# A change to a kernel

A Trainium2 kernel in raw Bass. Each change is traced through the code before it is run; then its result is given, and at the end why.

## The inputs

From the reference program:

~~~python
kernel_name = 'mk_conv_preact_d2_conv_nhwc256_f69d02'
~~~

The reference program's inputs, by name, type and shape:

~~~text
x: float32 [8, 64, 64, 256]
L0_conv_dw_w: float32 [3, 3, 1, 256]
L0_conv_dw_b: float32 [256]
L0_conv_om_w: float32 [256, 864]
L0_conv_om_b: float32 [864]
L0_conv_vp_w: float32 [256, 256]
L0_conv_vp_b: float32 [256]
L0_conv_op_w: float32 [256, 256]
L1_conv_kernel: float32 [3, 3, 256, 256]
L1_conv_bias: float32 [256]
~~~

## The kernel

This version passes the check below. Parts that the changes do not touch are left out, as marked.

~~~python
from contextlib import ExitStack
import concourse.bass as bass
import numpy as np
from concourse import mybir
F32 = mybir.dt.float32
BF16 = mybir.dt.bfloat16
ALU = mybir.AluOpType
ACT = mybir.ActivationFunctionType
AX_X = mybir.AxisListType.X
P = 128
H = W = 64
HW = H * W
C = 256
CH = C // P
G, GC = 32, 8
TAPS = 9
Q = P // G
QR = H // Q
SR = 4
STEPS = QR // SR
TOK = SR * W
WR = SR + 4
# ... lines 23 to 34 stand in the diff
    if not isinstance(value, int) or value > 0:
        eng.wait_ge(sem, value)
def bg_before(n, j):
    return n * BG_IMG + (0 if j == 0 else j * (DW_UNITS + V_UNITS) + V_UNITS)
def row_groups(j):
    return [0, 1] if j == 0 else [j + 1]
def shares(count, part, parts):
    return range(count * part // parts, count * (part + 1) // parts)
def layer0_stats(nc, x, consts, tables, NI):
    with ExitStack() as ctx:
        sb = lambda name, shape, dt=F32: ctx.enter_context(nc.sbuf_tensor(name, shape, dt))
        sem = lambda name: ctx.enter_context(nc.semaphore(name))
# ... lines 47 to 53 left out
        with nc.Block() as block:
            @block.sync
            def _(sp):
                def image(n):
                    for h in range(CH):
                        at_least(sp, half_summed[h], n)
                        src = x[bass.ds(n, 1)].rearrange("n (h p) t -> (n h) p t", p=P)
                        sp.dma_start(xt[:, h, :], src[h]).then_inc(x_loaded[h], 16)
# ... lines 62 to 65 left out
            def _(dve):
                def image(n):
                    for h in range(CH):
                        dve.wait_ge(x_loaded[h], (n + 1) * 16)
                        if h == 0:
                            at_least(dve, kept, n)
                        for i in range(HW // 512):
                            last = nc.vector.bn_stats(bs[:, h, i, :], xt[:, h, 512 * i:512 * i + 512])
                        last.then_inc(half_summed[h], 1)
                    for h in range(CH):
                        dve.wait_ge(half_summed[h], n + 1)
                    nc.vector.tensor_scalar(bs_all[:, bass.ds(n, 1), :].rearrange("p n s -> p (n s)"),
                                            bs[:, :, :, :].rearrange("p h i s -> p (h i s)"), 1.0, None,
                                            ALU.mult).then_inc(kept, 1)
# ... lines 80 to 89 left out
def group_tables(nc, mv, consts, tables, NI, u):
    NS = NI * CH
    with ExitStack() as ctx:
        sb = lambda name, shape, dt=F32: ctx.enter_context(nc.sbuf_tensor(name, shape, dt))
        sem = lambda name: ctx.enter_context(nc.semaphore(name))
        mean = sb(u + "mean", [P, NS])
        var = sb(u + "var", [P, NS])
        ps = ctx.enter_context(nc.psum_tensor(u + "ps", [P, 2, 512], F32))
# ... lines 98 to 140 left out
def layer0(nc, x, zeros, w_dram, x2, consts, tables, mv2, reach, NI):
    with ExitStack() as ctx:
        sb = lambda name, shape, dt=F32: ctx.enter_context(nc.sbuf_tensor(name, shape, dt))
        psum = lambda name, shape: ctx.enter_context(nc.psum_tensor(name, shape, F32))
        sem = lambda name: ctx.enter_context(nc.semaphore(name))
        win = sb("win", [P, CH, Q, WR, W])
        xdw = sb("xdw", [P, CH, Q, TOK])
        val = sb("val", [P, GC, VR, VW])
        hat = sb("hat", [P, 2, 2, 3, TOK])
        msk = sb("msk", [P, 2, TOK])
        over = sb("over", [P, 2, TOK], BF16)
# ... lines 152 to 168 stand in the diff
        vpb = sb("vpb", [P, GC])
        mv_now = sb("mv_now", [P, CH, 2])
        gn = sb("gn", [P, 2, 2, CH])
        bs2 = sb("bs2", [P, CH, STEPS * 2, 6])
# ... lines 173 to 182 stand in the diff
        mwy_done, prod_done, wadd_done = sem("mwy_done"), sem("prod_done"), sem("wadd_done")
        pv_full, add_done, add_out = sem("pv_full"), sem("add_done"), sem("add_out")
        vadd_done = sem("vadd_done")
        acc_sent, xres_loaded = sem("acc_sent"), sem("xres_loaded")
        pj_full, pj_added, stats2 = sem("pj_full"), sem("pj_added"), sem("stats2")
# ... lines 188 to 194 stand in the diff
            if NI > 2:
                with eng.Fori(1, NI - 1) as n:
                    for j in range(STEPS):
                        step(n, j, False, False)
            for j in range(STEPS):
                step(NI - 1, j, False, j == STEPS - 1)
        def following(n, j):
            return (n, j + 1) if j < STEPS - 1 else (n + 1, 0)
        def previous(n, j):
            return (n, j - 1) if j > 0 else (n - 1, STEPS - 1)
        x_v = x.rearrange("n (h p) (r w) -> n p h r w", p=P, w=W)
        x2_v = x2.rearrange("n (h p) (r w) -> n p h r w", p=P, w=W)
        def image(v, n):
            return v[n] if isinstance(n, int) else v[bass.ds(n, 1)].rearrange("n p h r w -> p (n h) r w")
        def window_edge(q, j):
            lo = QR * q + SR * j - 2
            return max(0, -lo), WR - max(0, lo + WR - H)
# ... lines 212 to 235 stand in the diff
                    sp.wait_ge(vadd_done, (SHIFTS) * (s + 1))
                    sp.wait_ge(add_out, s + 1)
                    for q in range(Q):
                        for h in range(CH):
                            g0 = G * q + h * (G // CH)
                            sp.dma_start(acc_t[:, h, q * TOK:(q + 1) * TOK], acc[g0:g0 + G // CH, :, :])\
                                .then_inc(acc_sent, 16)
                    for q in range(Q):
                        r0 = QR * q + SR * j
                        sp.dma_start(xres[:, :, q, :].rearrange("p h (r w) -> p h r w", w=W),
                                     image(x_v, n)[:, :, r0:r0 + SR, :]).then_inc(xres_loaded, 16)
                def store_x2(n, j):
                    s = STEPS * n + j
                    sp.wait_ge(stats2, 4 * (s + 1))
                    for q in range(Q):
                        r0 = QR * q + SR * j
                        sp.dma_start(image(x2_v, n)[:, :, r0:r0 + SR, :],
# ... lines 253 to 265 stand in the diff
                send_acc(NI - 1, STEPS - 1)
                store_x2(NI - 1, STEPS - 1)
# ... lines 268 to 276 stand in the diff
                def normalise(n, j):
# ... lines 278 to 299 stand in the diff
                def keep_values(n, j, part, parts):
                    s = STEPS * n + j
                    if part == 0 and (not isinstance(s, int) or s > 2):
                        act.wait_ge(vadd_done, SHIFTS * (s - 2))
                    for i in shares(V_UNITS * len(row_groups(j)), part, parts):
                            g, cp, par = row_groups(j)[i // V_UNITS], i % V_UNITS, i % 2
                            unit = bg_before(n, j) + i
                            act.wait_ge(bg_full, unit + 1)
                            for c in (2 * cp, 2 * cp + 1):
                                src = ps_bg[:, par, (c % 2) * TOK:(c % 2 + 1) * TOK].rearrange("p (r w) -> p r w", w=W)
                                parts = [(0, P, 0, SR)]
                                if g == 0:
                                    parts = [(0, G, 2, SR), (G, 2 * G, 0, SR), (2 * G, P, 0, SR)]
                                elif g == STEPS:
                                    parts = [(0, 2 * G, 0, SR), (2 * G, 3 * G, 0, SR), (3 * G, P, 0, 2)]
                                for p0, p1, r0, r1 in parts:
                                    last = nc.scalar.activation(
                                        val[p0:p1, c, SR * g + r0:SR * g + r1, 2:2 + W], src[p0:p1, r0:r1, :],
                                        ACT.Identity, bias=vpb[p0:p1, c:c + 1])
                            last.then_inc(bg_free, 1)
                def hats(n, j, k):
# ... lines 321 to 324 left out
                    nc.scalar.activation(msk[:, par, :], ps_m[:, 0, :], ACT.Identity,
                                         bias=omb[:, 18 + k:19 + k]).then_inc(msk_free, 1)
                    for a in range(2):
                        d, b, nb = ps_xy[:, par, a, :], omb[:, 2 * k + a:2 * k + a + 1], nomb[:, 2 * k + a:2 * k + a + 1]
                        nc.scalar.activation(hat[:, par, a, 1, :], d, ACT.Abs, bias=b).then_inc(abs_done, 1)
                    for a in range(2):
                        d, b, nb = ps_xy[:, par, a, :], omb[:, 2 * k + a:2 * k + a + 1], nomb[:, 2 * k + a:2 * k + a + 1]
                        nc.scalar.activation(hat[:, par, a, 0, :], d, ACT.Relu, bias=nb, scale=-1.0)
                        last = nc.scalar.activation(hat[:, par, a, 2, :], d, ACT.Relu, bias=b)
                    last.then_inc(om_free, 1)
# ... lines 335 to 337 left out
                    nc.scalar.activation(over[:, :, :], hat[:, par, :, 1, :], ACT.Relu, bias=consts["minus1"][:, 0:1],
                                         accum_out=over_sum[:, j % 2, k:k + 1]).then_inc(w0_done, 1)
                    act.wait_ge(w0_done, t + 1)
                    nc.scalar.activation(hat[:, par, :, 1, :], hat[:, par, :, 1, :], ACT.Copy, bias=1.0,
                                         scale=-1.0).then_inc(hat_full, 1)
                def summed(n, j):
# ... lines 344 to 354 stand in the diff
                    if not last:
                        n1, j1 = following(n, j)
                        normalise(n1, j1)
                    for k in range(2, TAPS):
# ... lines 359 to 366 stand in the diff
                steps_of_images(act, step, None)
# ... lines 368 to 390 stand in the diff
                    r0 = 0 if g == 0 else SR
# ... lines 392 to 398 stand in the diff
                                                  vpw[:, h, c, :], win[:, h, q, r0:r0 + SR, :],
                                                  start=h == 0, stop=h == CH - 1)
                    if ci == 1:
                        mm.then_inc(bg_full, 1)
                def offsets(n, j, k, part=None):
                    t = (STEPS * n + j) * TAPS + k
                    par = (j + k) % 2
                    for i in range(3) if part is None else [part]:
                        if i == 0:
                            if k == 0:
                                pe.wait_ge(bg_free, bg_before(*following(n, j)))
                            at_least(pe, om_free, t - 1)
                        comp = (2 * k, 2 * k + 1, 18 + k)[i]
                        dst = (ps_xy[:, par, 0, :], ps_xy[:, par, 1, :], ps_m[:, 0, :])[i]
                        if i == 2:
                            at_least(pe, msk_free, t)
                        for h in range(CH):
                            for q in range(Q):
                                mm = nc.tensor.matmul(dst[G * q:G * q + G, :], omw[:, h, comp, :], xdw[:, h, q, :],
# ... lines 418 to 431 stand in the diff
                    for i in shares(V_UNITS * len(row_groups(j)), part, parts):
# ... lines 433 to 444 stand in the diff
                        offsets(n, j, k)
                        if not last:
                            all_values(*following(n, j), k - 2, TAPS - 2)
                    if not last:
# ... lines 449 to 465 stand in the diff
                for i in range(AHEAD):
# ... lines 467 to 473 stand in the diff
            @block.vector
# ... lines 475 to 485 stand in the diff
                    at_least(dve, pv_full, SHIFTS * s)
                    def mask_rows(k):
                        t, par = TAPS * s + k, (j + k) % 2
                        dve.wait_ge(hat_full, t + 1)
                        nc.vector.tensor_tensor(mwy[:, par, :, :], hat[:, par, 1, :, :],
                                                msk[:, par, :].unsqueeze(1).to_broadcast([P, 3, TOK]), ALU.mult)\
                            .then_inc(mwy_done, 1)
                    def product(dst, k, rect):
# ... lines 494 to 496 left out
                        return nc.vector.tensor_tensor(
                            dst, hat[:, par, 0, c:d, :].unsqueeze(1).to_broadcast(shape),
                            mwy[:, par, a:b, :].unsqueeze(2).to_broadcast(shape), ALU.mult)
                    mask_rows(0)
                    for k in range(TAPS):
                        t = TAPS * s + k
# ... lines 503 to 508 stand in the diff
                            product(prod[:, a:b, c:d, :], k, (a, b, c, d))
                        for a, b, c, d in new:
                            ins = product(ws[:, ky + a:ky + b, kx + c:kx + d, :], k, (a, b, c, d))
                        ins.then_inc(prod_done, 1)
                        if k + 1 < TAPS:
                            mask_rows(k + 1)
# ... lines 515 to 520 left out
                    dve.wait_ge(wadd_done, (TAPS - 1) * (s + 1))
                def sample(n, j, first):
                    s = STEPS * n + j
                    dve.wait_ge(bg_free, bg_before(*following(n, j)))
# ... lines 525 to 533 left out
                    def add(uv):
                        a = acc[:, C_PE:GC, :]
                        dve.wait_ge(pv_full, SHIFTS * s + uv + 1)
# ... lines 537 to 539 left out
                        else:
                            dve.wait_ge(vadd_done, SHIFTS * s + uv)
                            ins = nc.vector.tensor_tensor(a, a, p, ALU.add)
                        ins.then_inc(vadd_done, 1)
                    multiply(0)
                    for uv in range(SHIFTS):
# ... lines 546 to 557 stand in the diff
                    if u == 0:
# ... lines 559 to 565 stand in the diff
                    for u in range(4):
                        oh, tb = u // 2, u % 2
                        nc.vector.bn_stats(bs2[:, oh, 2 * j + tb, :], xres[:, oh, 2 * tb:2 * tb + 2, :].rearrange("p q t -> p (q t)"))\
                            .then_inc(stats2, 1)
                def aggregate(n):
                    for h in range(CH):
                        nc.vector.bn_aggr(mv_now[:, h, :], bs2[:, h, :, :]).then_inc(aggr2, 1)
                    dve.wait_ge(aggr2, CH * (n + 1))
                    nc.vector.tensor_scalar(mv2[:, bass.ds(n, 1), :, :].rearrange("p n h s -> p (n h s)"),
                                            mv_now[:, :, :].rearrange("p h s -> p (h s)"), 1.0, None,
                                            ALU.mult).then_inc(mv_kept, 1)
# ... lines 577 to 596 left out
def layer0_any_offset(nc, x, w_dram, x2, consts, tables, mv2, reach, NI):
# ... lines 598 to 600 left out
    CT = 512
    with ExitStack() as ctx:
        sb = lambda name, shape, dt=F32: ctx.enter_context(nc.sbuf_tensor(name, shape, dt))
        sem = lambda name: ctx.enter_context(nc.semaphore(name))
        xi = sb("g_x", [P, CH, HW])
        xpad = sb("g_xpad", [P, CH, H + 2, W + 2])
        xdw = sb("g_xdw", [P, CH, HW])
# ... lines 608 to 613 left out
        acc = sb("g_acc", [P, GC, TOK])
# ... lines 615 to 623 left out
        omw = sb("g_omw", [P, CH, 27, G])
        vpw = sb("g_vpw", [P, CH, C])
        opw = sb("g_opw", [P, CH, C])
        dww = sb("g_dww", [P, CH, TAPS])
        dwb = sb("g_dwb", [P, CH])
        omb = sb("g_omb", [P, 27])
# ... lines 630 to 632 left out
        ps = ctx.enter_context(nc.psum_tensor("g_ps", [P, 8, CT], F32))
# ... lines 634 to 656 left out
        gn_kept, chain, kept_dma = sem("g_gn_kept"), sem("g_chain"), sem("g_kept_dma")
# ... lines 658 to 660 left out
        x_v = x.rearrange("n (h p) t -> n p h t", p=P)
# ... lines 662 to 665 left out
        with nc.Block() as block:
            @block.sync
            def _(sp):
                with sp.If(sp.value_load(flag[0:1, 0:1], min_val=0, max_val=1) > 0):
                    for dst, name in ((dww, "dww"), (dwb, "dwb"), (omw, "omw"), (omb, "omb"), (vpw, "vpw_c"),
                                      (vpb, "vpb_c"), (opw, "opw")):
                        sp.dma_start(dst[:], w_dram[name]).then_inc(s_weights, 16)
# ... lines 673 to 679 left out
                    sp.wait_ge(s_zeroed, 16 * CH * -(-PADH // (GC * SR)))
                    with sp.Fori(0, NI) as n:
                        sp.dma_start(xi[:, :, :], of_image(x_v, n)).then_inc(x_in, 16)
# ... lines 683 to 688 left out
                        with sp.Fori(0, STEPS) as j:
                            with sp.Fori(0, 2 * R + 1) as u:
                                take(sp, rows_used, 1)
                                for q in range(Q):
                                    sp.dma_start(rows[G * q:G * q + G, :, :, :],
                                                 vpad_g[:, :, bass.ds(j * SR + u + QR * q, SR), :]).then_inc(rows_in, 16)
# ... lines 695 to 702 left out
                            for q in range(Q):
                                sp.dma_start(xres[:, :, q, :],
                                             of_image(x_v, n)[:, :, bass.ds(j * TOK + QR * W * q, TOK)]).then_inc(xres_in, 16)
# ... lines 706 to 714 left out
            def _(act):
                with act.If(act.value_load(flag[0:1, 0:1], min_val=0, max_val=1) > 0):
                    act.wait_ge(s_weights, 16 * 7)
                    take(act, x_free, 1)
                    with act.Fori(0, NI) as n:
                        nc.scalar.activation(gn[:, :, :], tables[:, 0:2, bass.ds(n * CH, CH)], ACT.Copy).then_inc(gn_kept, 1)
                        take(act, gn_kept, 1)
                        take(act, x_in, 16)
                        for h in range(CH):
# ... lines 724 to 726 left out
                            last.then_inc(x_normed_v, 1)
# ... lines 728 to 730 left out
                        for u in range(CH * HW // CT):
                            h, t = u % CH, u // CH
                            take(act, v_bank, 1)
                            nc.scalar.activation(xi[:, h, CT * t:CT * t + CT], ps[:, 0, :], ACT.Identity,
                                                 bias=vpb[:, h:h + 1]).then_inc(chain_a, 1)
# ... lines 736 to 861 left out
def layer1(nc, x2, w_dram, out, consts, tables, NI):
    CT = HW // 8
# ... lines 864 to 867 left out
    with ExitStack() as ctx:
        sb = lambda name, shape, dt=F32: ctx.enter_context(nc.sbuf_tensor(name, shape, dt))
        sem = lambda name: ctx.enter_context(nc.semaphore(name))
# ... lines 871 to 881 left out
        bias = sb("c_bias", [P, CH])
        scale = sb("c_scale", [P, CH])
        gn = sb("c_gn", [P, 2, 2, CH])
        gn_kept = sem("c_gn_kept")
        ps_c = [ctx.enter_context(nc.psum_tensor(f"ps_c{i}", [P, 8, W], F32)) for i in range(BANKS)]
        ps_b = [ctx.enter_context(nc.psum_tensor(f"ps_b{i}", [P, 8, W], F32)) for i in range(2)]
        ps_alpha = ctx.enter_context(nc.psum_tensor("ps_alpha", [P, 512], F32))
# ... lines 889 to 897 left out
        QUARTERS = 4
# ... lines 899 to 913 left out
        with nc.Block() as block:
# ... lines 915 to 921 left out
                def image(n, b, last):
                    for i in range(QUARTERS):
                        sp.wait_ge(added, UNITS * n + UNITS // QUARTERS * (i + 1))
                        at = slice(HW // QUARTERS * i, HW // QUARTERS * (i + 1))
                        sp.dma_start(of_image(out_v, n)[:, :, at], xb[:, b, :, at]).then_inc(stored, 16)
                    if isinstance(n, int) and n + 2 >= NI:
                        return
                    sp.wait_ge(stored, 16 * QUARTERS * (n + 1))
                    sp.dma_start(xb[:, b, :, :], of_image(x2_v, n + 2)).then_inc(x_loaded[b], 16)
# ... lines 931 to 933 left out
            def _(act):
# ... lines 935 to 939 left out
                def sizes(n, b, t):
                    i = CHUNKS * n + t
                    if t == 0:
                        nc.scalar.activation(gn[:, b, :, :], tables[:, 0:2, bass.ds(n * CH, CH)], ACT.Copy)\
                            .then_inc(gn_kept, 1)
                        act.wait_ge(gn_kept, n + 1)
# ... lines 946 to 951 left out
                    last.then_inc(sized, 1)
# ... lines 953 to 963 left out
                def image(n, b, last):
                    pair_of[0] = pair(n, b) + b
                    for u in range(UNITS):
                        t = u - UNITS // 2
                        if t >= 0 and not last:
                            sizes(n + 1, 1 - b, t)
                        act.wait_ge(mult_done, UNITS * n + u + 1)
                        v = res[:, u % BANKS, :]
                        nc.scalar.activation(v, v, ACT.Identity, bias=bias[:, u % CH:u % CH + 1],
                                             scale=scale[:, u % CH:u % CH + 1]).then_inc(affine_done, 1)
                        if t >= 1 and not last:
                            keep_beta(n + 1, t - 1)
                    if not last:
                        keep_beta(n + 1, CHUNKS - 1)
# ... lines 978 to 980 left out
            def _(pe):
# ... lines 982 to 988 left out
                mm.then_inc(alpha_part, 1)
# ... lines 990 to 998 left out
                def image(n, b, last):
                    pe.wait_ge(signed, CH * (n + 1))
                    for u in range(UNITS):
                        t, oh = u // CH, u % CH
                        i = UNITS * n + u
                        if not isinstance(i, int) or i >= BANKS:
                            pe.wait_ge(mult_done, i - BANKS + 1)
                        for h in range(CH):
                            for k in range(TAPS):
                                ky, kx = k // 3, k % 3
                                mm = nc.tensor.matmul(
                                    ps_c[u % BANKS][:, :, :], ksgn[:, h, k, P * oh:P * oh + P],
                                    sgn[:, b, h, 8 * t + ky:8 * t + ky + 8, kx:kx + W],
                                    start=h == 0 and k == 0, stop=h == CH - 1 and k == TAPS - 1)
                        mm.then_inc(conv_full, 1)
                        if u >= UNITS // 2 and not last:
                            mean_size(n + 1, u - UNITS // 2)
                images(pe, image)
            @block.gpsimd
            def _(pool):
                def image(n, b, last):
                    for u in range(UNITS):
                        t, oh = u // CH, u % CH
                        pool.wait_ge(affine_done, UNITS * n + u + 1)
                        v = xb[:, b, oh, CT * t:CT * t + CT]
                        nc.gpsimd.tensor_tensor(v, v, res[:, u % BANKS, :], ALU.add).then_inc(added, 1)
                images(pool, image)
            @block.vector
            def _(dve):
                for r in (0, PAD - 1):
# ... lines 1029 to 1032 left out
                    last = nc.vector.memset(hsum[:, r, :], 0.0)
                last.then_inc(cleared, 1)
# ... lines 1035 to 1052 left out
                def down(n, b, t):
# ... lines 1054 to 1057 left out
                    dst = box[:, b, 8 * t:8 * t + 8, :]
# ... lines 1059 to 1061 left out
                    nc.vector.tensor_tensor(dst, dst, hsum[:, 8 * t + 2:8 * t + 10, :], ALU.add).then_inc(box_done, 1)
# ... lines 1063 to 1083 left out
                def image(n, b, last):
                    for u in range(UNITS):
                        t = u // CH
                        i = UNITS * n + u
                        if u == UNITS // 2 and not last:
                            signs(n + 1, 1 - b, pair(n, b) + b)
                        if u >= UNITS // 2 and not last:
                            add_halves(n + 1, u - UNITS // 2)
                        dve.wait_ge(conv_full, i + 1)
                        dve.wait_ge(box_done, CHUNKS * n + t + 1)
                        if not isinstance(i, int) or i >= BANKS:
                            dve.wait_ge(added, i - BANKS + 1)
                        nc.vector.tensor_tensor(res[:, u % BANKS, :].rearrange("p (r w) -> p r w", w=W),
                                                ps_c[u % BANKS][:, :, :], box[:, b, 8 * t:8 * t + 8, :], ALU.mult)\
                            .then_inc(mult_done, 1)
                        t = u - UNITS // 2
                        if t >= 1 and not last:
                            across(n + 1, t - 1)
                        if t >= 2 and not last:
                            down(n + 1, 1 - b, t - 2)
                    if not last:
                        across(n + 1, CHUNKS - 1)
                        down(n + 1, 1 - b, CHUNKS - 2)
                        down(n + 1, 1 - b, CHUNKS - 1)
                images(dve, image)
def layout(inputs, NI=8):
    f = lambda name: np.asarray(inputs[name])
    halves = lambda a: np.ascontiguousarray(a.reshape((CH, P) + a.shape[1:]).swapaxes(0, 1))
    per_block = lambda a: np.ascontiguousarray(np.tile(a, (Q, 1)))
    mean8 = np.kron(np.eye(P // GC), np.full((GC, GC), 1.0 / GC)).astype(np.float32)
# ... lines 1114 to 1119 stand in the diff
        "vpw": halves(f("L0_conv_vp_w").reshape(C, G, GC).swapaxes(1, 2)),
        "vpb": per_block(f("L0_conv_vp_b").reshape(G, GC)),
        "opw": halves(f("L0_conv_op_w")),
        "vpw_c": halves(f("L0_conv_vp_w")),
        "vpb_c": halves(f("L0_conv_vp_b")),
        "kernel": halves(f("L1_conv_kernel").reshape(TAPS, C, C).swapaxes(0, 1)),
# ... lines 1126 to 1131 left out
def program(nc, d, out, NI=8):
    x2 = nc.dram_tensor("x2", (NI, C, HW), F32, kind="Internal").ap()
    with ExitStack() as ctx:
        sb = lambda name, shape, dt=F32: ctx.enter_context(nc.sbuf_tensor(name, shape, dt))
        consts = {"ident": sb("ident", [P, P]), "mean8": sb("mean8", [P, P]),
                  "minus1": sb("minus1", [P, 1]), "spare": sb("spare", [P, 8])}
        tables = sb("tables", [P, 3, NI * CH])
# ... lines 1139 to 1142 left out
        with nc.Block() as block:
            @block.sync
            def _(sp):
                sp.dma_start(consts["mean8"][:, :], d["mean8"]).then_inc(setup, 16)
                sp.wait_ge(setup, 16)
            @block.vector
            def _(dve):
                nc.vector.memset(consts["minus1"][:, :], -1.0).then_inc(setup_v, 1)
# ... lines 1151 to 1170 left out
~~~

## The check

Each version is built for the chip and then run in the instruction-level simulator with its race detector on. The run must end, and the outputs must be finite and agree with the reference within bounds. A version can fail by a data race, a semaphore race, a deadlock, NaN or inf, wrong values, a read of memory that it has not written, or a refusal by the build. The simulator fills memory that was never written with NaN and refuses most reads of bytes that still belong to an earlier tile. The race detector takes semaphore waits and drains, with what follows from them, as order. Queue order serves between TensorE's matmuls and transposes, except in the row-tile case below; on another engine it does not order a compute instruction's write after an earlier compute instruction's read, whatever the distance. It also counts as data races, when nothing orders them, two engines on one PSUM bank and 32-partition quadrant, reads included; two matmuls from different row tiles of one tiling mode into one bank and quadrant; and two Pool instructions in which different Q7 cores both read or both write the same 16 partitions, the cores being counted from each operand's start partition. A wait on an engine's compute instruction covers its earlier compute instructions. Most reads of SBUF or PSUM bytes last written under another tensor's name are refused, padding included.

## Change 1, to the kernel above

~~~diff
--- before.py
+++ after.py
@@ -23,12 +23,13 @@
 VR, VW = QR + 4, W + 4
 D5 = 5
 SHIFTS = D5 * D5
-C_PE = 4
+C_PE = 6
 PBUF = 4
 DW_UNITS = 4
 V_UNITS = GC // 2
 BG_IMG = STEPS * DW_UNITS + (STEPS + 1) * V_UNITS
 GROUP = C // 32
+KROWS, CB = 3 * 32, P // 32
 FARTHEST = H - 1
 EPS = 1e-5
 def at_least(eng, sem, value):
@@ -152,17 +153,22 @@
         over_sum = sb("over_sum", [P, 2, TAPS])
         over_max = sb("over_max", [P, 1])
         mwy = sb("mwy", [P, 2, 3, TOK])
-        prod = sb("prod", [P, 3, 3, TOK])
         wsum = sb("wsum", [P, D5, D5, TOK])
         pv = sb("pv", [P, PBUF, GC, TOK])
+        prod = pv[:, 2:PBUF, :, :].rearrange("p b c t -> p (b c t)")[:, 0:3 * 3 * TOK]\
+            .rearrange("p (a b t) -> p a b t", a=3, b=3)
         acc = sb("acc", [P, GC, TOK])
         acc_t = sb("acc_t", [P, CH, Q * TOK])
         xres = sb("xres", [P, CH, Q, TOK])
-        diag = sb("diag", [P, CH, TAPS, P])
+        tri = sb("tri", [KROWS, CB, Q, SR, W])
+        diag = sb("diag", [KROWS, CH, CB, 3, 32])
+        eye3 = sb("eye3", [KROWS, 32])
+        gn_all = sb("gn_all", [KROWS, CB, 2, NI * CH])
+        gn_tri = sb("gn_tri", [KROWS, 2, CB * 2, CH])
         omw = sb("omw", [P, CH, 27, G])
         vpw = sb("vpw", [P, CH, GC, G])
         opw = sb("opw", [P, CH, C])
-        dww = sb("dww", [P, CH, TAPS])
+        dww = sb("dww", [KROWS, CH, CB, 3])
         dwb = sb("dwb", [P, CH])
         omb = sb("omb", [P, 27])
         nomb = sb("nomb", [P, 27])
@@ -173,10 +179,10 @@
         ps_xy = psum("ps_xy", [P, 2, 2, TOK])
         ps_m = psum("ps_m", [P, 2, TOK])
         ps_bg = psum("ps_bg", [P, 2, 512])
-        ps_add = psum("ps_add", [P, C_PE // 2, 2, TOK])
-        ps_pj = psum("ps_pj", [P, 512])
+        ps_add = psum("ps_add", [P, 3 * 2, TOK])
         weights_loaded, diag_made, val_zero = sem("weights_loaded"), sem("diag_made"), sem("val_zero")
         win_loaded, win_normed = sem("win_loaded"), sem("win_normed")
+        tri_loaded, tri_normed, gn_spread = sem("tri_loaded"), sem("tri_normed"), sem("gn_spread")
         bg_full, bg_free = sem("bg_full"), sem("bg_free")
         om_full, om_free, msk_free = sem("om_full"), sem("om_free"), sem("msk_free")
         abs_done, w0_done, hat_full = sem("abs_done"), sem("w0_done"), sem("hat_full")
@@ -188,7 +194,7 @@
         gn_kept = sem("gn_kept")
         x2_stored, over_done, aggr2 = sem("x2_stored"), sem("over_done"), sem("aggr2")
         mv_kept = sem("mv_kept")
-        WL = 16 * 9
+        WL = 16 * 10
         def steps_of_images(eng, step, images_first):
             for j in range(STEPS):
                 step(0, j, j == 0, False)
@@ -212,24 +218,46 @@
         with nc.Block() as block:
             @block.sync
             def _(sp):
-                for dst, name in ((dww, "dww"), (dwb, "dwb"), (omw, "omw"), (omb, "omb"), (vpw, "vpw"),
+                for dst, name in ((dww, "dww3"), (eye3, "eye3"), (dwb, "dwb"), (omw, "omw"), (omb, "omb"), (vpw, "vpw"),
                                   (vpb, "vpb"), (opw, "opw")):
                     sp.dma_start(dst[:], w_dram[name]).then_inc(weights_loaded, 16)
                 sp.dma_start(consts["ident"][:, :], w_dram["ident"]).then_inc(weights_loaded, 16)
                 sp.dma_start(consts["spare"][:, :], w_dram["ident"][:, 0:8]).then_inc(weights_loaded, 16)
+                for ky in range(3):
+                    for c in range(CB):
+                        sp.dma_start(gn_all[32 * ky:32 * ky + 32, c, :, :], tables[32 * c:32 * c + 32, 0:2, :])\
+                            .then_inc(gn_spread, 16)
                 def load_window(n, j):
-                    at_least(sp, bg_full, bg_before(n, j))
+                    if not (isinstance(n, int) and n == 0 and j == 0):
+                        n0, j0 = previous(n, j)
+                        sp.wait_ge(bg_full, bg_before(n0, j0) + V_UNITS * len(row_groups(j0)))
                     for q in range(Q):
                         lo, hi = window_edge(q, j)
+                        if j > 0:
+                            lo = SR
                         r0 = QR * q + SR * j - 2
                         sp.dma_start(win[:, :, q, lo:hi, :], image(x_v, n)[:, :, r0 + lo:r0 + hi, :])\
                             .then_inc(win_loaded, 16)
-                    for q in (0, Q - 1):
-                        lo, hi = window_edge(q, j)
-                        if q == 0 and j == 0:
-                            sp.dma_start(win[:, :, q, 0:2, :], zeros).then_inc(win_loaded, 16)
-                        elif q == Q - 1 and j == STEPS - 1:
-                            sp.dma_start(win[:, :, q, WR - 2:WR, :], zeros).then_inc(win_loaded, 16)
+                    if j == 0:
+                        sp.dma_start(win[:, :, 0, 0:2, :], zeros).then_inc(win_loaded, 16)
+                    elif j == STEPS - 1:
+                        sp.dma_start(win[:, :, Q - 1, WR - 2:WR, :], zeros).then_inc(win_loaded, 16)
+                def load_tri(n, j, h):
+                    at_least(sp, bg_full, bg_before(n, j) if h == 0 else
+                             bg_before(n, j) + V_UNITS * len(row_groups(j)) + DW_UNITS // 2)
+                    for ky in range(3):
+                        dst = tri[32 * ky:32 * ky + 32, :, :, :, :]
+                        r0 = SR * j + ky - 1
+                        src = image(x_v, n)[:, h].rearrange("(c p) r w -> p c r w", p=32)
+                        for q in range(Q):
+                            lo, hi = max(0, -(QR * q + r0)), min(SR, H - (QR * q + r0))
+                            sp.dma_start(dst[:, :, q, lo:hi, :],
+                                         src[:, :, QR * q + r0 + lo:QR * q + r0 + hi, :]).then_inc(tri_loaded, 16)
+                    zero_rows = zeros[0:32].rearrange("p h r w -> p (h r) w")
+                    if j == 0:
+                        sp.dma_start(tri[0:32, :, 0, 0, :], zero_rows).then_inc(tri_loaded, 16)
+                    elif j == STEPS - 1:
+                        sp.dma_start(tri[64:96, :, Q - 1, SR - 1, :], zero_rows).then_inc(tri_loaded, 16)
                 def send_acc(n, j):
                     s = STEPS * n + j
                     at_least(sp, x2_stored, 16 * Q * s)
@@ -253,13 +281,21 @@
                                      xres[:, :, q, :].rearrange("p h (r w) -> p h r w", w=W))\
                             .then_inc(x2_stored, 16)
                 load_window(0, 0)
+                load_tri(0, 0, 0)
                 load_window(0, 1)
+                load_tri(0, 0, 1)
+                load_tri(0, 1, 0)
                 def step(n, j, first, last):
                     if not first:
                         send_acc(*previous(n, j))
-                    if not last and not (isinstance(n, int) and n == NI - 1 and j >= STEPS - 2):
-                        n2, j2 = following(*following(n, j))
+                    n2, j2 = following(*following(n, j))
+                    more = not (isinstance(n, int) and n == NI - 1 and j >= STEPS - 2)
+                    if more:
                         load_window(n2, j2)
+                    if not last:
+                        load_tri(*following(n, j), 1)
+                    if more:
+                        load_tri(n2, j2, 0)
                     if not first:
                         store_x2(*previous(n, j))
                 steps_of_images(sp, step, None)
@@ -268,9 +304,13 @@
                 sp.wait_ge(x2_stored, 16 * Q * STEPS * NI)
             def loads_before(n, j):
                 return n * (STEPS * Q + 2) + j * Q + (1 if j > 0 else 0)
+            def tri_loads_before(n, j, h):
+                each = lambda j: 3 * Q + (1 if j in (0, STEPS - 1) else 0)
+                return n * 2 * sum(each(i) for i in range(STEPS)) + 2 * sum(each(i) for i in range(j)) + h * each(j)
             @block.scalar
             def _(act):
                 act.wait_ge(weights_loaded, WL)
+                act.wait_ge(gn_spread, 16 * 3 * CB)
                 nc.scalar.mul(nomb[:, :], omb[:, :], -1.0).then_inc(abs_done, 1)
                 act.wait_ge(abs_done, 1)
                 act.wait_ge(val_zero, 1)
@@ -278,22 +318,40 @@
                     n_loads = Q + (1 if j in (0, STEPS - 1) else 0)
                     nc.scalar.activation(gn[:, j % 2, :, :], tables[:, 0:2, bass.ds(n * CH, CH)], ACT.Copy)\
                         .then_inc(gn_kept, 1)
-                    act.wait_ge(gn_kept, STEPS * n + j + 1)
+                    nc.scalar.activation(gn_tri[:, j % 2, :, :],
+                                         gn_all[:, :, :, bass.ds(n * CH, CH)].rearrange("p c s n -> p (c s) n"),
+                                         ACT.Copy).then_inc(gn_kept, 1)
+                    act.wait_ge(gn_kept, 2 * (STEPS * n + j + 1))
                     act.wait_ge(win_loaded, 16 * (loads_before(n, j) + n_loads))
                     for h in range(CH):
                         scale, shift = gn[:, j % 2, 0, h:h + 1], gn[:, j % 2, 1, h:h + 1]
-                        parts = [(0, Q, 0, WR)]
+                        parts = [(0, Q, SR, WR)]
                         if j == 0:
                             parts = [(0, 1, 2, WR), (1, Q, 0, WR)]
                         elif j == STEPS - 1:
-                            parts = [(0, Q - 1, 0, WR), (Q - 1, Q, 0, WR - 2)]
+                            parts = [(0, Q - 1, SR, WR), (Q - 1, Q, SR, WR - 2)]
                         for q0, q1, r0, r1 in parts:
                             v = win[:, h, q0:q1, r0:r1, :]
                             last = nc.scalar.activation(v, v, ACT.Identity, bias=shift, scale=scale)
                     last.then_inc(win_normed, 1)
-                def keep_depthwise(n, j):
-                    for u in range(DW_UNITS):
-                        h, qp = u // 2, u % 2
+                def normalise_tri(n, j, h):
+                    act.wait_ge(tri_loaded, 16 * (tri_loads_before(n, j, h) + 3 * Q + (1 if j in (0, STEPS - 1) else 0)))
+                    parts = [(0, KROWS, 0, Q, 0, SR)]
+                    if j == 0:
+                        parts = [(0, KROWS, 0, 1, 1, SR), (32, 64, 0, 1, 0, 1), (64, KROWS, 0, 1, 0, 1),
+                                 (0, KROWS, 1, Q, 0, SR)]
+                    elif j == STEPS - 1:
+                        parts = [(0, KROWS, 0, Q - 1, 0, SR), (0, KROWS, Q - 1, Q, 0, SR - 1),
+                                 (0, 64, Q - 1, Q, SR - 1, SR)]
+                    for c in range(CB):
+                        for p0, p1, q0, q1, r0, r1 in parts:
+                            v = tri[p0:p1, c, q0:q1, r0:r1, :]
+                            last = nc.scalar.activation(v, v, ACT.Identity, bias=gn_tri[p0:p1, j % 2, 2 * c + 1, h:h + 1],
+                                                        scale=gn_tri[p0:p1, j % 2, 2 * c, h:h + 1])
+                    last.then_inc(tri_normed, 1)
+                def keep_depthwise(n, j, h):
+                    for u in range(2 * h, 2 * h + 2):
+                        qp = u % 2
                         act.wait_ge(bg_full, bg_before(n, j) + V_UNITS * len(row_groups(j)) + u + 1)
                         nc.scalar.activation(xdw[:, h, 2 * qp:2 * qp + 2, :], ps_bg[:, u % 2, :], ACT.Identity,
                                              bias=dwb[:, h:h + 1]).then_inc(bg_free, 1)
@@ -344,11 +402,13 @@
                     s = STEPS * n + j
                     act.wait_ge(add_done, SHIFTS * (s + 1))
                     at_least(act, acc_sent, 16 * CH * Q * s)
-                    nc.scalar.activation(acc[:, 0:C_PE, :], ps_add[:, :, :, :].rearrange("p b c t -> p (b c) t"),
-                                         ACT.Copy).then_inc(add_out, 1)
+                    nc.scalar.activation(acc[:, 0:C_PE, :], ps_add[:, 0:C_PE, :], ACT.Copy).then_inc(add_out, 1)
                 normalise(0, 0)
+                normalise_tri(0, 0, 0)
                 keep_values(0, 0, 0, 1)
-                keep_depthwise(0, 0)
+                keep_depthwise(0, 0, 0)
+                normalise_tri(0, 0, 1)
+                keep_depthwise(0, 0, 1)
                 hats(0, 0, 0)
                 hats(0, 0, 1)
                 def step(n, j, first, last):
@@ -359,8 +419,12 @@
                         hats(n, j, k)
                         if not last:
                             keep_values(n1, j1, k - 2, TAPS - 2)
+                            if k == 4:
+                                normalise_tri(n1, j1, 0)
                     if not last:
-                        keep_depthwise(n1, j1)
+                        keep_depthwise(n1, j1, 0)
+                        normalise_tri(n1, j1, 1)
+                        keep_depthwise(n1, j1, 1)
                         hats(n1, j1, 0)
                         hats(n1, j1, 1)
                     summed(n, j)
@@ -368,23 +432,24 @@
             @block.tensor
             def _(pe):
                 pe.wait_ge(weights_loaded, WL)
-                pe.wait_ge(diag_made, CH * TAPS)
-                def depthwise(n, j, u, part):
+                pe.wait_ge(diag_made, CH * CB * 3)
+                def depthwise(n, j, u):
                     h, qp = u // 2, u % 2
-                    bank = u % 2
-                    out = ps_bg[:, bank, :].rearrange("p (q r w) -> p q r w", q=2, w=W)
-                    order = [4, 0, 1, 2, 3, 5, 6, 7, 8]
-                    if part == 0:
-                        at_least(pe, bg_free, bg_before(n, j) + V_UNITS * len(row_groups(j)) + u - 1)
-                    for i in range(3 * part, 3 * part + 3):
-                        ky, kx = order[i] // 3, order[i] % 3
-                        r0 = 1 + ky
+                    s = STEPS * n + j
+                    if qp == 0:
+                        pe.wait_ge(tri_normed, CH * s + h + 1)
+                    if u < 2 or (isinstance(s, int) and s < 2):
+                        pe.wait_ge(bg_free, bg_before(n, j) + V_UNITS * len(row_groups(j)) + u - 1)
+                    else:
+                        pe.wait_ge(pj_added, 4 * (s - 2) + u - 1)
+                    for kx in (1, 0, 2):
                         o0, o1 = max(0, 1 - kx), W - max(0, kx - 1)
-                        src = win[:, h, 2 * qp:2 * qp + 2, r0:r0 + SR, o0 + kx - 1:o1 + kx - 1]
-                        mm = nc.tensor.matmul(out[:, :, :, o0:o1], diag[:, h, order[i], :], src,
-                                              start=i == 0, stop=i == TAPS - 1)
-                    if part == 2:
-                        mm.then_inc(bg_full, 1)
+                        for c in range(CB):
+                            out = ps_bg[32 * c:32 * c + 32, u % 2, :].rearrange("p (q r w) -> p q r w", q=2, w=W)
+                            src = tri[:, c, 2 * qp:2 * qp + 2, :, o0 + kx - 1:o1 + kx - 1]
+                            mm = nc.tensor.matmul(out[:, :, :, o0:o1], diag[:, h, c, kx, :], src,
+                                                  start=kx == 1, stop=kx == 2)
+                    mm.then_inc(bg_full, 1)
                 def values(n, j, i, ci):
                     g, cp, u = row_groups(j)[i // V_UNITS], i % V_UNITS, i
                     bank, c = u % 2, 2 * cp + ci
@@ -392,7 +457,11 @@
                     if u == 0 and ci == 0:
                         pe.wait_ge(win_normed, STEPS * n + j + 1)
                     if ci == 0:
-                        at_least(pe, bg_free, bg_before(n, j) + u - 1)
+                        s = STEPS * n + j
+                        if u < 2 and (not isinstance(s, int) or s > 2):
+                            pe.wait_ge(pj_added, 4 * (s - 3) + u + 3)
+                        else:
+                            at_least(pe, bg_free, bg_before(n, j) + u - 1)
                     for h in range(CH):
                         for q in range(Q):
                             mm = nc.tensor.matmul(ps_bg[G * q:G * q + G, bank, ci * TOK:(ci + 1) * TOK],
@@ -418,14 +487,17 @@
                                                       start=h == 0, stop=h == CH - 1)
                     if part in (None, 2):
                         mm.then_inc(om_full, 1)
-                def project(n, j, u):
+                def project(n, j, u, tail=False):
                     s = STEPS * n + j
                     oh, tb = u // 2, u % 2
                     if u == 0:
                         pe.wait_ge(acc_sent, 16 * CH * Q * (s + 1))
-                    at_least(pe, pj_added, 4 * s + u)
+                    if tail:
+                        at_least(pe, pj_added, 4 * s + u - 1)
+                    else:
+                        pe.wait_ge(bg_free, bg_before(*following(*following(*following(n, j)))) - DW_UNITS + u + 1)
                     for h in range(CH):
-                        mm = nc.tensor.matmul(ps_pj[:, :], opw[:, h, P * oh:P * oh + P],
+                        mm = nc.tensor.matmul(ps_bg[:, u % 2, :], opw[:, h, P * oh:P * oh + P],
                                               acc_t[:, h, 512 * tb:512 * tb + 512], start=h == 0, stop=h == CH - 1)
                     mm.then_inc(pj_full, 1)
                 def all_values(n, j, part, parts):
@@ -433,12 +505,14 @@
                         for ci in range(2):
                             values(n, j, i, ci)
                 def ahead(n, j, i):
-                    if i < DW_UNITS * 3:
-                        depthwise(n, j, i // 3, i % 3)
+                    if i < DW_UNITS:
+                        depthwise(n, j, i)
                     else:
-                        offsets(n, j, (i - DW_UNITS * 3) // 3, i % 3)
-                AHEAD = DW_UNITS * 3 + 2 * 3
-                EARLY = 3
+                        offsets(n, j, (i - DW_UNITS) // 3, i % 3)
+                AHEAD = DW_UNITS + 2 * 3
+                EARLY = 2
+                AT = {9: 2, 10: 3} | {14 + i: DW_UNITS + i for i in range(6)}
+                PROJECT_AT = {2: 0, 3: 1, 12: 2, 13: 3}
                 def step(n, j, first, last):
                     s = STEPS * n + j
                     for k in range(2, TAPS):
@@ -449,17 +523,16 @@
                         for i in range(EARLY):
                             ahead(*following(n, j), i)
                     for uv in range(SHIFTS):
-                        if not first and uv in (2, 7, 12, 17):
-                            project(*previous(n, j), (uv - 2) // 5)
-                        if not last and uv < SHIFTS - 1:
-                            for i in shares(AHEAD - EARLY, uv, SHIFTS - 1):
-                                ahead(*following(n, j), EARLY + i)
+                        if not first and uv in PROJECT_AT:
+                            project(*previous(n, j), PROJECT_AT[uv], last)
+                        if not last and uv in AT:
+                            ahead(*following(n, j), AT[uv])
                         pe.wait_ge(pv_full, SHIFTS * s + uv + 1)
                         if uv == 0:
                             at_least(pe, add_out, s)
-                        for i in range(C_PE // 2):
-                            mm = nc.tensor.matmul(ps_add[:, i, :, :], consts["ident"][:, :],
-                                                  pv[:, uv % PBUF, 2 * i:2 * i + 2, :],
+                        for c in range(0, C_PE, 2):
+                            at = slice(c, min(c + 2, C_PE))
+                            mm = nc.tensor.matmul(ps_add[:, at, :], consts["ident"][:, :], pv[:, uv % PBUF, at, :],
                                                   start=uv == 0, stop=uv == SHIFTS - 1)
                         mm.then_inc(add_done, 1)
                 all_values(0, 0, 0, 1)
@@ -467,7 +540,7 @@
                     ahead(0, 0, i)
                 steps_of_images(pe, step, None)
                 for u in range(4):
-                    project(NI - 1, STEPS - 1, u)
+                    project(NI - 1, STEPS - 1, u, True)
             @block.gpsimd
             def _(pool):
                 nc.gpsimd.memset(val[:, :, :, :], 0.0).then_inc(val_zero, 1)
@@ -475,11 +548,12 @@
             def _(dve):
                 dve.wait_ge(weights_loaded, WL)
                 for h in range(CH):
-                    for k in range(TAPS):
-                        nc.vector.tensor_scalar(diag[:, h, k, :], consts["ident"][:, :], dww[:, h, k:k + 1], None,
-                                                ALU.mult).then_inc(diag_made, 1)
+                    for c in range(CB):
+                        for kx in range(3):
+                            nc.vector.tensor_scalar(diag[:, h, c, kx, :], eye3[:, :], dww[:, h, c, kx:kx + 1], None,
+                                                    ALU.mult).then_inc(diag_made, 1)
                 nc.vector.memset(over_max[:, :], 0.0).then_inc(diag_made, 1)
-                dve.wait_ge(diag_made, CH * TAPS + 1)
+                dve.wait_ge(diag_made, CH * CB * 3 + 1)
                 def weights(n, j):
                     s = STEPS * n + j
                     ws = wsum[:, :, :, :]
@@ -503,6 +577,9 @@
                         ky, kx = k // 3, k % 3
                         new, old = tap_rects(ky, kx)
                         dve.wait_ge(mwy_done, t + 1)
+                        if k == 1:
+                            at_least(dve, add_done, SHIFTS * s)
+                            at_least(dve, vadd_done, SHIFTS * s)
                         if k > 1:
                             dve.wait_ge(wadd_done, (TAPS - 1) * s + k - 1)
                         for a, b, c, d in old:
@@ -546,12 +623,13 @@
                         if uv + 1 < SHIFTS:
                             multiply(uv + 1)
                         add(uv)
-                        if not first and uv in (5, 10, 15, 20):
-                            residual(*previous(n, j), uv // 5 - 1)
+                        if not first and uv in RESIDUAL_AT:
+                            residual(*previous(n, j), RESIDUAL_AT[uv])
                     if j == 1 and not (isinstance(n, int) and n == 0):
                         aggregate(n - 1)
                     if not first:
                         statistics(*previous(n, j))
+                RESIDUAL_AT = {5: 0, 6: 1, 15: 2, 16: 3}
                 def residual(n, j, u):
                     s = STEPS * n + j
                     oh, tb = u // 2, u % 2
@@ -559,7 +637,7 @@
                         dve.wait_ge(xres_loaded, 16 * Q * (s + 1))
                     dve.wait_ge(pj_full, 4 * s + u + 1)
                     v = xres[:, oh, 2 * tb:2 * tb + 2, :].rearrange("p q t -> p (q t)")
-                    nc.vector.tensor_tensor(v, ps_pj[:, :], v, ALU.add).then_inc(pj_added, 1)
+                    nc.vector.tensor_tensor(v, ps_bg[:, u % 2, :], v, ALU.add).then_inc(pj_added, 1)
                 def statistics(n, j):
                     s = STEPS * n + j
                     dve.wait_ge(pj_added, 4 * (s + 1))
@@ -1114,6 +1192,9 @@
     return {
         "x": np.ascontiguousarray(f("x")[:NI].reshape(NI, HW, C).swapaxes(1, 2)),
         "dww": halves(f("L0_conv_dw_w").reshape(TAPS, C).T),
+        "dww3": np.ascontiguousarray(f("L0_conv_dw_w").reshape(3, 3, CH, CB, 32).transpose(0, 4, 2, 3, 1)
+                                     .reshape(KROWS, CH, CB, 3)),
+        "eye3": np.tile(np.eye(32, dtype=np.float32), (3, 1)),
         "dwb": halves(f("L0_conv_dw_b")),
         "omw": halves(f("L0_conv_om_w").reshape(C, G, 27).swapaxes(1, 2)),
         "omb": per_block(f("L0_conv_om_b").reshape(G, 27)),
~~~

### Trace

1. Inventory, in diff order.
- Constants: C_PE 4→6, KROWS=96, CB=4.
- Buffers: `prod` becomes a view of `pv` slots 2 and 3; new `tri`, `eye3`, `gn_all`, `gn_tri`; `diag` and `dww` shrink.
- PSUM: `ps_add` has 3 banks, `ps_pj` is gone. New semaphores `tri_loaded`, `tri_normed`, `gn_spread`; WL=160.
- SP: `load_window` brings only rows 4..8 when j>0; `load_tri` is new.
- ACT: `gn_tri`, `normalise_tri`, and `keep_depthwise` per half.
- PE: depthwise from `tri`, projection in `ps_bg`, new schedule and waits.
- DVE: `diag` in 96 rows, a wait at k==1, residuals at 5, 6, 15, 16 from `ps_bg`.
- Layout: `dww3`, `eye3`.

2. Space. PSUM: `ps_xy` 2 + `ps_m` 1 + `ps_bg` 2 + `ps_add` 6·256·4=6144 B=3 banks, total 8. SBUF: `tri` +16384, small ones about +790, `prod` −9216, `diag` −6144: growth about 1.8 KB. The printed large buffers sum near 204 KB before, so about 206 KB against about 212,800 B. Fits.

3. Does the alias `prod` cover the right bytes? 9·256=2304 elements of 4096: all of slot 2 and 256 of slot 3, contiguous, same tensor name. Who still reads those bytes when `product` writes? The PE adds and the DVE adds of step s-1. At k==1, `at_least(dve, add_done, SHIFTS * s)` and the same for `vadd_done` cover both; `pv_full` at the top covers the earlier writes. Tap 0 is the first, so old rectangles start at k=1; `tap_rects` is left out. In the other direction, `dve.wait_ge(wadd_done, (TAPS - 1) * (s + 1))` ends `weights` before slot 2 is multiplied into. Ordered both ways.

4. Can that k==1 wait hang? add_done=25s needs PE to end step s-1. At uv 14..19 PE runs `offsets(s,0..1)`, needing `om_free` ≥ 9s and `msk_free` ≥ 9s+1. ACT supplies these from hats of step s-1 and `hats(s,0)`, whose buffers were last read in `weights(s-1)`. Nothing there needs `weights(s)`.

5. Window rows. Values for j>0 use group j+1, rows 4..8; j=0 uses rows 0..8. Loads and normalise parts agree: j=3, q=3 loads 4..6, zeros fill 6..8, normalise runs 4..6. `load_window` waits for previous values: for (0,1), 0+8=8; for (n,0), bg_before(n-1,3)+4. PE had waited `win_normed`, so the earlier load and the ACT writes are ordered too. DMA counts stay Q plus one at j=0 and j=3.

6. `tri` contents. Partition 32ky+p, slot c, holds channel 128h+32c+p. j=0, q=0, ky=0: r0=-1, lo=1, zeros at row 0 of partitions 0..32. j=3, q=3, ky=2: start 61, hi=3, zeros at row 3 of 64..96. Normalise parts: j=0 skips row 0 of partitions 0..32; j=3 skips row 3 of 64..96. All other bytes are covered once; starts 0, 32, 64 with 96, 32, 32 rows, or 0 with 64. Both sides of the zero DMA have shape [32,4,64].

7. Counts on `tri_loaded`: each(j)=13,12,12,13, sum 50, 100 per image. (0,0,0) waits 16·13; (0,0,1) 16·26; (0,1,0) 16·38; (1,0,0) 16·113. Could two loads be in flight and mix? `load_tri(0,0,1)` waits bg_full≥8+2=10, after dw1, which is after tri_normed≥1, after the full count. `load_tri(0,1,0)` waits 12. One load at a time, and the same waits cover PE reads of the single buffer.

8. Depthwise arithmetic. `diag[32ky+p, m]` is δ·w[ky,kx], and `dww3` transposes to (ky,p,h,c,kx). The 96 rows sum over ky. kx order 1,0,2: kx=1 starts on all 64 columns; kx=0 writes 1..64 from 0..63; kx=2 writes 0..63 from 1..64. Each c starts in its own quadrant; the Trainium skill's PSUM page says `first_mm` clears one bank for the quadrants written, so slices do not disturb each other. All row tiles start at partition 0. DVE makes 24 `diag` pieces, and PE waits 24.

9. `gn_tri`. 12 DMAs, wait 16·12. (c s) merges with strides 32 and 16. `gn_kept` is raised twice per call and waited as 2(s+1). Is slot j%2 rewritten after unordered ACT reads? `keep_depthwise(s,1)` waits `bg_full` from matmuls which waited `tri_normed`; the rewrite comes later on ACT. Closed.

10. Sharing `ps_bg`. PE order in step s: values(s+1), dw0, dw1 (s+1), pj0, pj1 (s-1), dw2, dw3, pj2, pj3; banks alternate 0,1. Check each handover:
- dw0: bg_free ≥ index-1, the last values unit of bank 0.
- pj0: bg_free ≥ bg_before(s+2)-4+1, dw0 freed. For s=1: bg_before(3)=28, so 25; dw0 of step 2 is unit 24. Matches.
- dw2: pj_added ≥ 4(s-1)+1, pj0 added. With step 1 as target, the bg_free branch gives 17, unit 16 being dw0.
- pj2: dw2 freed.
- next values u=0, target v: pj_added ≥ 4(v-3)+3, pj2 of v-3; u=1 gives +4. Targets 1 and 2 use bg_free, with no projection before them.
- tail: pj_added ≥ 4s+u-1; for u=0 it is pj2 of the previous step.
Each handover waits on the last reader, and the second-last is covered through PE's earlier waits. No bank is met by two engines.

11. Cycles. PE dw2 at uv 9 needs residual 0 from DVE uv 5, which needs add_done of about uv 2: already given. residual 2 at uv 15 follows pj2 at 12. dw2 needs `tri_normed` half 1: SP step s gives `send_acc(s-1)`, window s+2 after values(s+1), tri(s+1,1) after dw1. All precede uv 9. `load_tri(s+2,0)` waits dw3 at uv 10; `store_x2` waits the DVE end. pj0 at uv 2 needs `acc_sent`, issued first in SP's step after `add_out` of s-1. Last image: j=2 loads tri(7,3,1), and tri(7,3,0) came at j=1. No cycle.

12. `xdw` is rewritten by `keep_depthwise(s+1,0)` after dw0's bg_full; PE issued dw0 after `offsets(s,8)`, and the Trainium skill's TensorE page has matmuls completing in order. `offsets(s+1,0)` waits for all dw frees.

13. `ps_add` slices 0:2, 2:4, 4:6 are one bank each; ACT copies six into `acc[:,0:6]`, DVE keeps 6:8. `add_out` guards reuse. WL: 8+2=10 DMAs. `tables` is written before this block. `dww` stays for the other path.

14. Weighing. No fault was followed to a failure. The riskiest new access is the projection matmul into `ps_bg[:, u % 2, :]`, closed by the bg_free wait at `- DW_UNITS + u + 1` and by `pj_added` on the other side; next is `prod` over `pv`, closed at k==1. The left-out parts of `multiply` and of the weight adds are a remaining doubt. The forecast is a pass.

Verdict before the run: it passes the check (chance of passing: 84 in 100).

### Result

The version failed with a data race.

~~~text
RaceCondition: Single-core race (core 0)
READ(xdw) without proper synchronization with prior op WRITE(xdw) which is Activation instruction #75, but this READ is only synchronized with Activation instructions through #74.
Prior Instruction I-1542 : ACT Activation wait:S[bg_full]>=11 out=[dt.float32@xdw_set+1024:[[2048, 128], [1, 512]]] in=[dt.float32@ps_bg_set:[[1024, 128], [1, 512]], dt.float32@dwb_set+1:[[2, 128], [1, 1]], 1, 0] func=ActivationFunctionType.Identity  update:S[bg_free]++1
Current Instruction I-4249 :  PE Matmult out=[dt.float32@ps_xy_set+256:[[1024, 32], [1, 256]]] in=[dt.float32@xdw_set+1024:[[2048, 128], [1, 256]], dt.float32@omw_set+896:[[1728, 128], [1, 32]]] start_tensor_calc=False stop_tensor_calc=True tile_size=(128, 32) tile_position=(0, 0) 
~~~

## Trying a fix

The message names ACT's write of `xdw` offset 1024, waiting `bg_full>=11`: depthwise unit 10, u=2. The PE reads it with `omw` offset 896 = 864 + 32, so component 1 of k=0, into `ps_xy` offset 256. The change sets the offset base in `ahead` to DW_UNITS=4 but keeps `i % 3`. Formerly the base was 12, divisible by 3. Now i=4, 5, 6 give parts 1, 2, 0. Part 1 runs before part 0, which holds the k=0 `bg_free>=12` wait; `tri_normed` orders the PE only through #74. Part 2 also raises `om_full` before part 0 is computed. The part must count from DW_UNITS. This cures both prologue and `AT` calls; an extra wait would leave `om_full` early. No other printed call derives a part so.

~~~diff
--- before.py
+++ after.py
@@ -509,5 +509,5 @@
                         depthwise(n, j, i)
                     else:
-                        offsets(n, j, (i - DW_UNITS) // 3, i % 3)
+                        offsets(n, j, (i - DW_UNITS) // 3, (i - DW_UNITS) % 3)
                 AHEAD = DW_UNITS + 2 * 3
                 EARLY = 2
~~~

Indices 4 to 9 now give parts 0, 1, 2 for k=0 and again for k=1. The `bg_free>=12` wait precedes all reads of `xdw` in the first step, and `om_full` rises after all three components. No count or space total changes. The shared `ps_bg` handovers and single `tri` buffer recount correctly; the remaining risk is a second fault in left-out lines or in the `prod` alias. A pass is likely. Chance of passing: 86 in 100.

The patched version passed the check.

The pass confirms that counting the part from `DW_UNITS` clears the reported race and that no later fault was hidden in this check. It does not show separately that the early `om_full` would have failed. The patch cures the fault: it adds no wait and gives up no overlap or part of the change. Both the prologue and the `AT` calls go through the one edited line. The patched version was not run on a chip.

## Why change 1 failed

A wait inside one part of split work by itself protects only that part and the parts issued after it. Before the change the old base, a multiple of 3, kept that order in `ahead`, so the `if i == 0:` waits led. A chip would be exposed too: the Trainium skill's architecture overview calls unsynchronised access by independent engines a real hazard.

The trace in hindsight. Step 12 went wrong with "`offsets(s+1,0)` waits for all dw frees". It assumed that the first call is part 0. Step 4 did not evaluate the fourth argument either, but its counts hold: the calls at uv 14..19 need `om_free` ≥ 9s and `msk_free` ≥ 9s+1 in either order. Step 1 was wrong, without effect on the result, that `dww` shrinks: it goes from 18 to 24 elements per partition.

The changed line `offsets(n, j, (i - DW_UNITS) // 3, i % 3)` stands in the hunk that moves the base; its quotient follows the new base and its remainder does not. Running i = 4 by hand would have shown it.

Step 10's handovers of `ps_bg` recount correctly (28, 25, 17).

To carry over. When a flattened work index gets a new base, evaluate both quotient and remainder for its first few values; a remainder taken without the base holds only while the base is a multiple of the divisor. Where waits sit in the first part and the increment in the last, check that the parts still run in that order.
